# Expert weight loading: finer DMA pieces per pair and pacing of the loads in the routed-expert phase

A Trainium2 kernel in raw Bass, reviewed for correctness before it was run.

## The reference

~~~python
import numpy as np
import jax
import jax.numpy as jnp
def _softmax(x, axis=-1):
    return jax.nn.softmax(x, axis=axis)
def _gelu(x):
    return jax.nn.gelu(x, approximate=True)
def _silu(x):
    return jax.nn.silu(x)
def _sigmoid(x):
    return jax.nn.sigmoid(x)
def _layernorm(x, axis=-1, eps=1e-05):
    m = jnp.mean(x, axis=axis, keepdims=True)
    v = jnp.var(x, axis=axis, keepdims=True)
    return (x - m) / jnp.sqrt(v + eps)
def _scatter_add(tgt, idx, src, axis=0):
    return tgt.at[idx].add(src)
def _segment_sum(src, seg, n):
    return jax.ops.segment_sum(src, seg, n)
kernel_name = 'mk_flamingo_gated_d2_seqx_r4_1784e0'
def setup_inputs(seed: int=0):
    np.random.seed(seed)
    _w = jnp.asarray
    def _rec_inputs():
        import jax
        import jax.numpy as jnp
        _rk = jax.random.key(seed)
        x = -0.000125 + 0.9999 * jax.random.normal(jax.random.fold_in(_rk, 1), (4, 512, 512), jnp.float32)
        _lenS = 512 - jax.random.randint(jax.random.fold_in(_rk, 7), (4,), 0, max(1, 512 // 4) + 1, jnp.int32)
        _lenS2 = 512 - jax.random.randint(jax.random.fold_in(_rk, 8), (4,), 0, max(1, 512 // 4) + 1, jnp.int32)
        itok_BxS_13_99985 = jax.random.randint(jax.random.fold_in(_rk, 11), (4, 512), 13, 99986, jnp.int32)
        _ctx_2048P = jax.random.normal(jax.random.fold_in(_rk, 12), (4, 16, 512), jnp.float32)
        _ctx_2048c = jax.random.dirichlet(jax.random.fold_in(_rk, 512), 0.3 * jnp.ones((16,), jnp.float32), (4, 512))
        _ctx_2048t = jnp.einsum('bsk,bkd->bsd', _ctx_2048c, _ctx_2048P)
        _ctx_2048t = _ctx_2048t * jax.lax.rsqrt(jnp.mean(jnp.square(_ctx_2048t)) + 1e-12) * 0.953939
        ctx_2048 = 6.82029e-06 + 0.0200006 * (_ctx_2048t + 0.3 * jax.random.normal(jax.random.fold_in(_rk, 612), (4, 512, 512), jnp.float32))
        _g = jax.random.normal(jax.random.fold_in(_rk, 9001), (2, 2), jnp.float32)
        _g = jnp.sign(_g) * jnp.maximum(jnp.abs(_g), 1.0) + (_g == 0) * 1.0
        g_xattn = _g[0]
        g_ffn = _g[1]
        return (x, itok_BxS_13_99985, ctx_2048, g_xattn, g_ffn)
    x, itok_BxS_13_99985, ctx_2048, g_xattn, g_ffn = _rec_inputs()
    def _L0_xattn_setup():
        import jax, jax.numpy as jnp
        import numpy as np
        B, S, D = (4, 1024, 512)
        E = 4
        F = 2048 // E
        VOCAB = 25000
        key = jax.random.key(seed)
        k1, k2, k3, k4, k5 = jax.random.split(key, 5)
        hidden_states = jax.random.normal(k1, (B, S, D), dtype=jnp.float32)
        token_ids = jax.random.randint(k2, (B, S), 0, VOCAB, dtype=jnp.int64)
        Wg = jax.random.normal(k3, (E, F, D), dtype=jnp.float32) * 0.02
        Wu = jax.random.normal(k4, (E, F, D), dtype=jnp.float32) * 0.02
        Wd = jax.random.normal(k5, (E, D, F), dtype=jnp.float32) * 0.02
        return {'hidden_states': hidden_states, 'token_ids': token_ids, 'Wg': Wg, 'Wu': Wu, 'Wd': Wd}
    _L0_xattn_all = _L0_xattn_setup()
    _L0_xattn_in = {k: v for k, v in _L0_xattn_all.items() if k in ()}
    del _L0_xattn_all
    def _L0_ffn_setup():
        import jax, jax.numpy as jnp
        import numpy as np
        BLOCK = 32
        SCALE_EMAX = 127.0
        def _quantize_elem(x, ebits, mfrac, max_norm):
            ax = jnp.abs(x)
            priv = jnp.floor(jnp.log2(jnp.where(ax == 0, 1.0, ax)))
            min_exp = float(-2 ** (ebits - 1) + 2)
            priv = jnp.maximum(priv, min_exp)
            scale = jnp.exp2(priv - mfrac)
            q = jnp.round(x / scale) * scale
            return jnp.clip(q, -max_norm, max_norm)
        def _quantize_mx(x, ebits, mfrac, emax_elem, max_norm):
            shp = x.shape
            xb = x.reshape(shp[:-1] + (shp[-1] // BLOCK, BLOCK))
            amax = jnp.max(jnp.abs(xb), axis=-1, keepdims=True)
            sexp = jnp.floor(jnp.log2(jnp.where(amax == 0, 1.0, amax))) - emax_elem
            sexp = jnp.clip(sexp, -SCALE_EMAX, SCALE_EMAX)
            scale = jnp.exp2(sexp)
            q = _quantize_elem(xb / scale, ebits, mfrac, max_norm) * scale
            return q.reshape(shp)
        def _q_act(x):
            return _quantize_mx(x, 2, 3.0, 2.0, 7.5)
        def _q_w(w):
            return _quantize_mx(w, 2, 1.0, 2.0, 6.0)
        def _mx_linear(x, w):
            return jnp.einsum('bsh,oh->bso', _q_act(x), _q_w(w))
        key = jax.random.key(seed)
        k1, k2, k3, k4 = jax.random.split(key, 4)
        B, S, H, I = (1, 1024, 512, 2048)
        x = jax.random.normal(k1, (B, S, H), dtype=jnp.float32)
        w_gate = jax.random.normal(k2, (I, H), dtype=jnp.float32) * 0.02
        w_up = jax.random.normal(k3, (I, H), dtype=jnp.float32) * 0.02
        w_down = jax.random.normal(k4, (H, I), dtype=jnp.float32) * 0.02
        return {'x': x, 'w_gate': w_gate, 'w_up': w_up, 'w_down': w_down}
    _L0_ffn_all = _L0_ffn_setup()
    _L0_ffn_in = {k: v for k, v in _L0_ffn_all.items() if k in ('w_gate', 'w_up', 'w_down')}
    del _L0_ffn_all
    def _L1_xattn_setup():
        import jax, jax.numpy as jnp
        import numpy as np
        N_HEAD = 8
        key = jax.random.key(seed)
        k1, k2, k3 = jax.random.split(key, 3)
        B, D, L = (4, 256, 512)
        q = jax.random.normal(k1, (B, D, L), dtype=jnp.float32)
        k = jax.random.normal(k2, (B, D, L), dtype=jnp.float32)
        v = jax.random.normal(k3, (B, D, L), dtype=jnp.float32)
        gamma = jnp.ones((), dtype=jnp.float32)
        return {'q': q, 'k': k, 'v': v, 'gamma': gamma}
    _L1_xattn_all = _L1_xattn_setup()
    _L1_xattn_in = {k: v for k, v in _L1_xattn_all.items() if k in ('gamma',)}
    del _L1_xattn_all
    def _L1_ffn_setup():
        import jax, jax.numpy as jnp
        import numpy as np
        E, K, H, F = (64, 6, 512, 192)
        G, KG = (8, 4)
        SHARED_F = 192
        SCALE = 2.5
        T = 2 * 256
        CAP = 2 * (T * K // E)
        def _grouped_topk(logits, bias):
            scores = jax.nn.sigmoid(logits.astype(jnp.float32))
            scores_b = scores + bias[None, :]
            gs = scores_b.reshape(-1, G, E // G)
            group_scores = jnp.sum(jax.lax.top_k(gs, 2)[0], axis=-1)
            gidx = jax.lax.top_k(group_scores, KG)[1]
            rows = jnp.arange(group_scores.shape[0])[:, None]
            group_mask = jnp.zeros_like(group_scores).at[rows, gidx].set(1.0)
            score_mask = jnp.repeat(group_mask, E // G, axis=-1) > 0
            tmp = jnp.where(score_mask, scores_b, -jnp.inf)
            topk_ids = jax.lax.top_k(tmp, K)[1]
            topk_w = jnp.take_along_axis(scores, topk_ids, axis=-1)
            topk_w = topk_w / jnp.sum(topk_w, axis=-1, keepdims=True)
            return (topk_w * SCALE, topk_ids)
        def _routed_moe(x, topk_w, topk_ids, w_gate, w_up, w_down):
            Tn = x.shape[0]
            flat_e = topk_ids.reshape(-1)
            order = jnp.argsort(flat_e)
            se = flat_e[order]
            pos = jnp.arange(Tn * K) - jnp.searchsorted(se, se, side='left')
            tok = order // K
            valid = pos < CAP
            slot = jnp.where(valid, pos, CAP)
            buf = jnp.zeros((E, CAP + 1, H), x.dtype).at[se, slot].set(x[tok])[:, :CAP]
            h = jax.nn.silu(jnp.einsum('ech,ehf->ecf', buf, w_gate)) * jnp.einsum('ech,ehf->ecf', buf, w_up)
            out = jnp.einsum('ecf,efh->ech', h, w_down)
            gathered = out[se, jnp.minimum(pos, CAP - 1)] * valid.astype(x.dtype)[:, None]
            w = topk_w.reshape(-1)[order].astype(x.dtype)[:, None]
            return jax.ops.segment_sum(gathered * w, tok, num_segments=Tn)
        key = jax.random.key(seed)
        ks = jax.random.split(key, 9)
        s = 0.02
        return dict(hidden_states=jax.random.normal(ks[0], (2, 256, H), jnp.float32), gate_w=jax.random.normal(ks[1], (H, E), jnp.float32) * s, bias=jax.random.normal(ks[2], (E,), jnp.float32) * s, w_gate=jax.random.normal(ks[3], (E, H, F), jnp.float32) * s, w_up=jax.random.normal(ks[4], (E, H, F), jnp.float32) * s, w_down=jax.random.normal(ks[5], (E, F, H), jnp.float32) * s, ws_gate=jax.random.normal(ks[6], (H, SHARED_F), jnp.float32) * s, ws_up=jax.random.normal(ks[7], (H, SHARED_F), jnp.float32) * s, ws_down=jax.random.normal(ks[8], (SHARED_F, H), jnp.float32) * s)
    _L1_ffn_all = _L1_ffn_setup()
    _L1_ffn_in = {k: v for k, v in _L1_ffn_all.items() if k in ('gate_w', 'bias', 'w_gate', 'w_up', 'w_down', 'ws_gate', 'ws_up', 'ws_down')}
    del _L1_ffn_all
    return {'x': x, 'itok_BxS_13_99985': itok_BxS_13_99985, 'ctx_2048': ctx_2048, 'g_xattn': g_xattn, 'g_ffn': g_ffn, 'L0_ffn_w_gate': _L0_ffn_in['w_gate'], 'L0_ffn_w_up': _L0_ffn_in['w_up'], 'L0_ffn_w_down': _L0_ffn_in['w_down'], 'L1_xattn_gamma': _L1_xattn_in['gamma'], 'L1_ffn_gate_w': _L1_ffn_in['gate_w'], 'L1_ffn_bias': _L1_ffn_in['bias'], 'L1_ffn_w_gate': _L1_ffn_in['w_gate'], 'L1_ffn_w_up': _L1_ffn_in['w_up'], 'L1_ffn_w_down': _L1_ffn_in['w_down'], 'L1_ffn_ws_gate': _L1_ffn_in['ws_gate'], 'L1_ffn_ws_up': _L1_ffn_in['ws_up'], 'L1_ffn_ws_down': _L1_ffn_in['ws_down']}
def reference(x, itok_BxS_13_99985, ctx_2048, g_xattn, g_ffn, L0_ffn_w_gate, L0_ffn_w_up, L0_ffn_w_down, L1_xattn_gamma, L1_ffn_gate_w, L1_ffn_bias, L1_ffn_w_gate, L1_ffn_w_up, L1_ffn_w_down, L1_ffn_ws_gate, L1_ffn_ws_up, L1_ffn_ws_down):
    import jax
    import jax.numpy as jnp
    def _L0_xattn_ref(hidden_states, token_ids, Wg, Wu, Wd):
        import jax, jax.numpy as jnp
        import numpy as np
        B, S, D = (4, 1024, 512)
        E = 4
        F = 2048 // E
        VOCAB = 25000
        tokens_per_expert = VOCAB // E
        tid = jnp.clip(token_ids, 0, VOCAB - 1)
        expert_ids = jnp.minimum(tid // tokens_per_expert, E - 1)
        out = jnp.zeros_like(hidden_states)
        for e in range(E):
            g = jax.nn.silu(jnp.einsum('bsd,fd->bsf', hidden_states, Wg[e]))
            u = jnp.einsum('bsd,fd->bsf', hidden_states, Wu[e])
            y = jnp.einsum('bsf,df->bsd', g * u, Wd[e])
            out = jnp.where((expert_ids == e)[..., None], y, out)
        return out
    def _L0_ffn_ref(x, w_gate, w_up, w_down):
        import jax, jax.numpy as jnp
        import numpy as np
        BLOCK = 32
        SCALE_EMAX = 127.0
        def _quantize_elem(x, ebits, mfrac, max_norm):
            ax = jnp.abs(x)
            priv = jnp.floor(jnp.log2(jnp.where(ax == 0, 1.0, ax)))
            min_exp = float(-2 ** (ebits - 1) + 2)
            priv = jnp.maximum(priv, min_exp)
            scale = jnp.exp2(priv - mfrac)
            q = jnp.round(x / scale) * scale
            return jnp.clip(q, -max_norm, max_norm)
        def _quantize_mx(x, ebits, mfrac, emax_elem, max_norm):
            shp = x.shape
            xb = x.reshape(shp[:-1] + (shp[-1] // BLOCK, BLOCK))
            amax = jnp.max(jnp.abs(xb), axis=-1, keepdims=True)
            sexp = jnp.floor(jnp.log2(jnp.where(amax == 0, 1.0, amax))) - emax_elem
            sexp = jnp.clip(sexp, -SCALE_EMAX, SCALE_EMAX)
            scale = jnp.exp2(sexp)
            q = _quantize_elem(xb / scale, ebits, mfrac, max_norm) * scale
            return q.reshape(shp)
        def _q_act(x):
            return _quantize_mx(x, 2, 3.0, 2.0, 7.5)
        def _q_w(w):
            return _quantize_mx(w, 2, 1.0, 2.0, 6.0)
        def _mx_linear(x, w):
            return jnp.einsum('bsh,oh->bso', _q_act(x), _q_w(w))
        gate = _mx_linear(x, w_gate)
        up = _mx_linear(x, w_up)
        inter = jax.nn.silu(gate) * up
        return _mx_linear(inter, w_down)
    def _L1_xattn_ref(q, k, v, gamma):
        import jax, jax.numpy as jnp
        import numpy as np
        N_HEAD = 8
        B, Dq, Lq = q.shape
        Dv, Lk = (v.shape[-2], v.shape[-1])
        h = N_HEAD
        dq = Dq // h
        dv = Dv // h
        qh = q.reshape(B, h, dq, Lq)
        kh = k.reshape(B, h, dq, Lk)
        vh = v.reshape(B, h, dv, Lk)
        scale = 1.0 / jnp.sqrt(jnp.asarray(dq, dtype=q.dtype))
        qk = jnp.einsum('bhdq,bhdl->bhql', qh, kh) * scale
        sm = jax.nn.softmax(qk, axis=-1)
        ret = jnp.einsum('bhql,bhdl->bhdq', sm, vh)
        ret = ret.reshape(B, Dv, Lq)
        return gamma * ret
    def _L1_ffn_ref(hidden_states, gate_w, bias, w_gate, w_up, w_down, ws_gate, ws_up, ws_down):
        import jax, jax.numpy as jnp
        import numpy as np
        E, K, H, F = (64, 6, 512, 192)
        G, KG = (8, 4)
        SHARED_F = 192
        SCALE = 2.5
        T = 2 * 256
        CAP = 2 * (T * K // E)
        def _grouped_topk(logits, bias):
            scores = jax.nn.sigmoid(logits.astype(jnp.float32))
            scores_b = scores + bias[None, :]
            gs = scores_b.reshape(-1, G, E // G)
            group_scores = jnp.sum(jax.lax.top_k(gs, 2)[0], axis=-1)
            gidx = jax.lax.top_k(group_scores, KG)[1]
            rows = jnp.arange(group_scores.shape[0])[:, None]
            group_mask = jnp.zeros_like(group_scores).at[rows, gidx].set(1.0)
            score_mask = jnp.repeat(group_mask, E // G, axis=-1) > 0
            tmp = jnp.where(score_mask, scores_b, -jnp.inf)
            topk_ids = jax.lax.top_k(tmp, K)[1]
            topk_w = jnp.take_along_axis(scores, topk_ids, axis=-1)
            topk_w = topk_w / jnp.sum(topk_w, axis=-1, keepdims=True)
            return (topk_w * SCALE, topk_ids)
        def _routed_moe(x, topk_w, topk_ids, w_gate, w_up, w_down):
            Tn = x.shape[0]
            flat_e = topk_ids.reshape(-1)
            order = jnp.argsort(flat_e)
            se = flat_e[order]
            pos = jnp.arange(Tn * K) - jnp.searchsorted(se, se, side='left')
            tok = order // K
            valid = pos < CAP
            slot = jnp.where(valid, pos, CAP)
            buf = jnp.zeros((E, CAP + 1, H), x.dtype).at[se, slot].set(x[tok])[:, :CAP]
            h = jax.nn.silu(jnp.einsum('ech,ehf->ecf', buf, w_gate)) * jnp.einsum('ech,ehf->ecf', buf, w_up)
            out = jnp.einsum('ecf,efh->ech', h, w_down)
            gathered = out[se, jnp.minimum(pos, CAP - 1)] * valid.astype(x.dtype)[:, None]
            w = topk_w.reshape(-1)[order].astype(x.dtype)[:, None]
            return jax.ops.segment_sum(gathered * w, tok, num_segments=Tn)
        orig_shape = hidden_states.shape
        x = hidden_states.reshape(-1, H)
        router_logits = x @ gate_w
        topk_w, topk_ids = _grouped_topk(router_logits, bias)
        y = _routed_moe(x, topk_w, topk_ids, w_gate, w_up, w_down)
        shared = jax.nn.silu(x @ ws_gate) * (x @ ws_up) @ ws_down
        return (y + shared).reshape(orig_shape)
    x = x + jnp.tanh(g_xattn[0]) * _L0_xattn_ref(_layernorm(x, axis=-1), itok_BxS_13_99985, ctx_2048, ctx_2048, ctx_2048)
    x = x + jnp.tanh(g_ffn[0]) * _L0_ffn_ref(_layernorm(x, axis=-1), L0_ffn_w_gate, L0_ffn_w_up, L0_ffn_w_down)
    x = x + jnp.tanh(g_xattn[1]) * _L1_xattn_ref(_layernorm(x, axis=-1), ctx_2048, ctx_2048, L1_xattn_gamma)
    x = x + jnp.tanh(g_ffn[1]) * _L1_ffn_ref(_layernorm(x, axis=-1), L1_ffn_gate_w, L1_ffn_bias, L1_ffn_w_gate, L1_ffn_w_up, L1_ffn_w_down, L1_ffn_ws_gate, L1_ffn_ws_up, L1_ffn_ws_down)
    return x
_drawn_inputs = setup_inputs
def setup_inputs(seed=0):
    import zlib
    import numpy as np
    out = dict(_drawn_inputs(seed))
    spreads = {'g_ffn': (-1.0, 0.6)}
    factors = {'L1_ffn_gate_w': 3.294,
     'L1_ffn_bias': 5.593,
     'L1_ffn_w_gate': 3.209,
     'L1_ffn_w_up': 3.143,
     'L1_ffn_w_down': 3.15}
    for name, (base, spread) in spreads.items():
        noise = np.random.default_rng([zlib.crc32(name.encode()), seed]).standard_normal(out[name].shape)
        drawn = base * np.exp(spread * noise) if base else spread * noise
        out[name] = jnp.asarray(drawn.astype(out[name].dtype))
    for name, factor in factors.items():
        out[name] = (out[name] * factor).astype(out[name].dtype)
    return out
~~~

## The kernel before

This version passed the check below.

Parts that the change does not touch are left out, as marked.

~~~python
from contextlib import ExitStack, contextmanager
import numpy as np
import concourse.bass as bass
from concourse import mybir
F32 = mybir.dt.float32
BF16 = mybir.dt.bfloat16
FP8 = mybir.dt.float8e4
F32R = mybir.dt.float32r
I32 = mybir.dt.int32
I16 = mybir.dt.int16
ALU = mybir.AluOpType
ACT = mybir.ActivationFunctionType
AX = mybir.AxisListType
P = 128
D = 512
B, S = 4, 512
T = B * S
NT = T // P
KD = D // P
EPS = 1e-5
VOCAB = 25000
E0 = 4
SLOTS = NT + E0 - 1
BOUNDS = [VOCAB // E0 * e for e in range(1, E0)]
I0 = 2048
KI = I0 // P
BLK = 32
EXP_MASK = 0x7F800000
EXP_MASK16 = EXP_MASK >> 16
W_MAGIC = 1.5 * 2.0 ** 22
W_TOP = 1.5
W_LOW = 0.25
A_SHIFT = 4
A_TOP = 1.875 / 2 ** A_SHIFT
HEADS = 8
DH = D // HEADS
E1, TOPK, F1 = 64, 6, 192
GROUPS, TOPG = 8, 4
PERG = E1 // GROUPS
CAP = 2 * (2 * 256 * TOPK // E1)
ROUTE_SCALE = 2.5
FR = F1 - P
ARENA_COLS = 14 * 1024
ROWS = T + CAP
RW = D + E1
# ... lines 46 to 49 left out
def stand(eng):
    eng.nop(nofuse=True)
class Steps:
    def __init__(self, eng, sem, done=0):
        self.eng, self.sem, self.fixed = eng, sem, done
        self.turn, self.per = None, 0
    def link(self, ins, plain=False):
        ins.then_inc(self.sem, 1)
        self.fixed += 1
# ... lines 59 to 71 left out
def build(nc, x, ids, ctx, g_xattn, g_ffn, w_gate, w_up, w_down, gamma, gate_w, bias,
# ... lines 73 to 76 left out
    slot_in = nc.dram_tensor("slot_in", [SLOTS * P, D], F32, kind="Internal").ap()
    slot_out = nc.dram_tensor("slot_out", [SLOTS * P, D], F32, kind="Internal").ap()
    rows = nc.dram_tensor("rows", [ROWS, RW], F32, kind="Internal").ap()
    with ExitStack() as st:
        def sb(name, shape, dt=F32):
            return st.enter_context(nc.sbuf_tensor(name, shape, dt))
        def sem(name):
            return st.enter_context(nc.semaphore(name))
# ... lines 85 to 90 left out
        X = sb("X", [P, NT, D])
        CT = sb("CT", [P, B, KD, S])
        SLAB = sb("SLAB", [P, 48 * 256])
        XNT = sb("XNT", [P, KD, T])
# ... lines 95 to 109 left out
        whole = [place.enter_context(nc.sbuf_tensor("ARENA", [P, ARENA_COLS], F32))]
# ... lines 111 to 116 left out
        WGT = SLAB[:, 0:4096].bitcast(BF16).rearrange("p (k i) -> p k i", k=KD)
        WUT = SLAB[:, 4096:8192].bitcast(BF16).rearrange("p (k i) -> p k i", k=KD)
        WDT = SLAB[:, 8192:12288].bitcast(BF16).rearrange("p (k d) -> p k d", k=KI)
        PS = st.enter_context(nc.psum_tensor("PS", [P, 8 * 512], F32))
# ... lines 121 to 144 left out
        HR = 5
# ... lines 146 to 206 left out
        with nc.Block() as block:
# ... lines 208 to 284 left out
            def _(dve):
# ... lines 286 to 289 left out
                own.link(dve.tensor_copy(tid, bank(0)[:, 0:NT]))
                for n, low in enumerate(BOUNDS):
                    own.link(dve.tensor_scalar(ge[:, n, :], tid, float(low), None, ALU.is_ge))
                own.link(dve.tensor_scalar(hot[:, :, 0], tid, float(BOUNDS[0]), None, ALU.is_lt))
# ... lines 294 to 340 left out
                def scales(n):
                    dve.wait_ge(w_in[n % 2], 48 * (n // 2) + 48)
                    dve.tensor_reduce(wmax, blocks(wraw[:, n % 2, :]), AX.X, ALU.max, apply_absolute_value=True).then_inc(wmax_ready, 1)
                    dve.wait_ge(wmax_ready, n + 1)
                    dve.tensor_scalar(wm[:, n % 4, :].bitcast(I16), wmax.bitcast(I16)[:, 1::2], EXP_MASK16, None,
# ... lines 346 to 406 left out
            def _(pe):
# ... lines 408 to 417 left out
                hot_flat = hot.rearrange("p i e -> p (i e)")
                pe.matmul(bank(1)[:, 0:NT * E0], below[:, :], hot_flat, start=True, stop=True).then_inc(counted, 1)
                pe.matmul(bank(2)[:, 0:NT * E0], ones_b[:, :], hot_flat, start=True, stop=True).then_inc(counted, 1)
                for t in range(8):
                    turn_ctx(t)
# ... lines 423 to 481 left out
            def _(act):
# ... lines 483 to 507 left out
                def weights(n):
                    act.wait_ge(wq_turned, n + 1)
                    src = bank(6, 2).bitcast(BF16).rearrange("p (m k s) -> p m k s", m=4, k=KD)
                    cols = slice(n * P, n * P + P)
                    act.activation(WGT[:, :, cols], src[:, 0], ACT.Copy)
                    act.activation(WUT[:, :, cols], src[:, 1], ACT.Copy)
                    r = n % 4
                    act.activation(WDT[:, 4 * (n // 4):4 * (n // 4) + 4, r * P:(r + 1) * P], src[:, 2], ACT.Copy).then_inc(wq_out, 1)
                normal_h(0)
                ht(0)
# ... lines 518 to 544 left out
        HI = I0 // 2
        NBH, NBI = D // BLK, HI // BLK
# ... lines 547 to 553 left out
        QT = arena(D, BF16).rearrange("p (r d) -> p r d", r=2)
# ... lines 555 to 559 left out
        IT = arena(I0 // 2, BF16)
# ... lines 561 to 568 left out
        MX_INV = float((254 - A_SHIFT) << 23)
# ... lines 570 to 572 left out
        with nc.Block() as block:
# ... lines 574 to 637 left out
            def _(dve):
                own = steps(dve, "dve")
                def enter(i, r, count):
# ... lines 641 to 643 left out
                    own.link(dve.scalar_tensor_tensor(out=one(X, i), in0=one(yg, i), scalar=tgate[:, 0:1], in1=one(X, i),
                                                      op0=ALU.mult, op1=ALU.add), plain=True)
                    own.link(dve.bn_stats(st1[:, par, :], one(X, i)), plain=True)
                    dve.bn_aggr(mv1[:, par, :], st1[:, par, :]).then_inc(x1_ready, 1)
                def measure_h(i, par):
# ... lines 649 to 651 left out
                    own.link(dve.tensor_scalar(hn, one(X, i), mv1[:, par, 0:1], rs1[:, par:par + 1], ALU.subtract, ALU.mult))
                    own.link(dve.tensor_reduce(hmax, blocks(hn), AX.X, ALU.max, apply_absolute_value=True))
                    own.link(dve.tensor_scalar(hm[:, par, :].bitcast(I32), hmax.bitcast(I32), EXP_MASK, None, ALU.bitwise_and))
                    dve.tensor_scalar(hinv.bitcast(I32), hm[:, par, :].bitcast(I32), -1.0, MX_INV, ALU.mult, ALU.add).then_inc(hinv_ready, 1)
                def cast_h(i):
                    dve.wait_ge(hy_ready, i + 1)
                    need(dve, qh_ready, i)
                    stand(dve)
                    dve.tensor_scalar(hc, hy, A_TOP, -A_TOP, ALU.min, ALU.max, saturate=False).then_inc(hc_ready, 1)
                def product(i, c, par):
                    dve.wait_ge(gsil_ready, i * 4 + (c + 1))
# ... lines 663 to 666 left out
                def measure_i(i, h, par):
                    dve.wait_ge(inter_ready, i * 4 + (2 * h + 2))
                    need(dve, iq_ready, i * 2 + (h - 3))
                    need(dve, iy_ready, i * 2 + (h - 1))
                    own.link(dve.tensor_reduce(imax, blocks(inter[:, par, h, :]), AX.X, ALU.max, apply_absolute_value=True))
                    own.link(dve.tensor_scalar(im[:, par, h, :].bitcast(I32), imax.bitcast(I32), EXP_MASK, None, ALU.bitwise_and))
                    dve.tensor_scalar(iinv[:, h, :].bitcast(I32), im[:, par, h, :].bitcast(I32), -1.0, MX_INV,
                                      ALU.mult, ALU.add).then_inc(iinv_ready, 1)
                def cast_i(i, h):
                    dve.wait_ge(iy_ready, i * 2 + (h + 1))
                    need(dve, iq_ready, i * 2 + (h - 1))
                    stand(dve)
                    dve.tensor_scalar(ic[:, h, :], iy[:, h, :], A_TOP, -A_TOP, ALU.min, ALU.max, saturate=False).then_inc(ic_ready, 1)
                def leave(i):
                    dve.wait_ge(down_done, i + 1)
                    own.link(dve.scalar_tensor_tensor(out=one(X, i), in0=bank(7), scalar=tgate[:, 5:6], in1=one(X, i),
                                                      op0=ALU.mult, op1=ALU.add), plain=True)
                    dve.bn_stats(one(stats, i), one(X, i)).then_inc(x2_ready, 1)
                for i in range(2):
# ... lines 686 to 717 left out
            def _(pe):
                def turn_h(i, par):
# ... lines 720 to 724 left out
                    last.then_inc(qh_turned, 1)
                def gate_up(i, c, par):
                    pe.wait_ge(qt_out, i + 1)
                    need(pe, inter_ready, i * 4 + (c - 1))
# ... lines 729 to 733 left out
                def turn_i(i, h, par):
# ... lines 735 to 739 left out
                    last.then_inc(it_turned, 1)
                def down(i):
                    need(pe, x2_ready, i)
                    for h in range(2):
# ... lines 744 to 747 left out
                def step(i, par):
                    if live(i, 0):
                        gate_up(i, 0, par)
                        gate_up(i, 1, par)
                    if live(i, -1):
                        turn_i(i - 1, 0, 1 - par)
                    if live(i, 0):
                        gate_up(i, 2, par)
                        gate_up(i, 3, par)
                    if live(i, -1):
                        turn_i(i - 1, 1, 1 - par)
                    if live(i, 1):
                        turn_h(i + 1, 1 - par)
                    if live(i, -1):
                        down(i - 1)
                turn_h(0, 0)
                walk(pe, step, 2, (NT - 4) // 2, NT + 1)
            @block.scalar
            def _(act):
                def qt(i, par):
                    act.wait_ge(qh_turned, i + 1)
                    need(act, gu_done, i * 4 - 4)
                    act.activation(QT[:, par, :], bank(4).bitcast(BF16)[:, 0:D], ACT.Copy).then_inc(qt_out, 1)
                def silu(i, c):
                    act.wait_ge(gu_done, i * 4 + (c + 1))
                    need(act, inter_ready, i * 4 + (c - 1))
                    act.activation(gsil[:, c % 2, :], bank(c % 2), ACT.Silu, scale=float(2 ** A_SHIFT)).then_inc(gsil_ready, 1)
                def it(i, h):
                    act.wait_ge(it_turned, i * 2 + (h + 1))
                    need(act, down_done, i)
                    act.activation(IT[:, HI * h:HI * (h + 1)], bank(5 + h).bitcast(BF16), ACT.Copy).then_inc(it_out, 1)
                def step(i, par):
                    if live(i, 0):
                        silu(i, 0)
                        silu(i, 1)
                    if live(i, -1):
                        it(i - 1, 0)
                    if live(i, 0):
                        silu(i, 2)
                        silu(i, 3)
                    if live(i, 1):
                        qt(i + 1, 1 - par)
                    if live(i, -1):
                        it(i - 1, 1)
                qt(0, 0)
                walk(act, step, 2, (NT - 4) // 2, NT + 1)
        k_in = [sem(f"k_in{r}") for r in range(4)]
        stats2_ready, rstd2_ready, q_ready, s_done, max_ready, e_ready, rec_ready = (
            sem(n) for n in ("stats2_ready", "rstd2_ready", "q_ready", "s_done", "max_ready", "e_ready", "rec_ready"))
        p_turned, pt0_out, pt1_out, rec_spread, rec_out = (
            sem(n) for n in ("p_turned", "pt0_out", "pt1_out", "rec_spread", "rec_out"))
        pv_done, pv_scaled, x_added, x3_ready = (sem(n) for n in ("pv_done", "pv_scaled", "x_added", "x3_ready"))
        ew_in = [(sem(f"ew_in{r}"), 0) for r in range(4)] + [(c_in[r], 16) for r in range(1, 4)]
        place.close()
        place = ExitStack()
        whole[0] = place.enter_context(nc.sbuf_tensor("ARENA4", [P, ARENA_COLS], F32))
        used[0] = 0
        keys4 = arena(4 * D).rearrange("p (r d) -> p r d", r=4)
        qn = arena(2 * D).rearrange("p (r d) -> p r d", r=2)
        prob = arena(8 * D).rearrange("p (r h d) -> p r h d", r=4, h=2)
        PT = [[xnt_flat[:, (2 * h + r) * 4 * D:(2 * h + r + 1) * 4 * D].rearrange("p (k d) -> p k d", k=KD) for r in range(2)]
              for h in range(2)]
        nmax = arena(8).rearrange("p (r h) -> p r h", h=2)
        esum = arena(16).rearrange("p (r h c) -> p r h c", r=2, h=2)
        rec = arena(16).rearrange("p (r h c) -> p r h c", r=2, h=2)
        rec_sb = arena(2 * D).rearrange("p (r d) -> p r d", r=2)
        pv_sb = arena(2 * D).rearrange("p (r d) -> p r d", r=2)
        SCALE = 1.0 / DH ** 0.5
        CH = D // P
        STEPS4 = NT * CH
        PW = 7
        EGU, ED = 4 * KD * F1, 3 * D
        x_flat = X[:, :, :].rearrange("p i d -> p (i d)")
        ct_flat = CT[:, :, :, :].rearrange("p b k s -> p (b k s)")
        spots = [(SLAB[:, 0:EGU], SLAB[:, EGU:EGU + ED]),
                 (SLAB[:, EGU + ED:2 * EGU + ED], SLAB[:, 2 * EGU + ED:2 * EGU + 2 * ED]),
                 (SLAB[:, 2 * EGU + 2 * ED:3 * EGU + 2 * ED], x_flat[:, 0:ED]),
                 (x_flat[:, ED:ED + EGU], x_flat[:, ED + EGU:2 * ED + EGU]),
                 (xnt_flat[:, 0:EGU], xnt_flat[:, EGU:EGU + ED]),
                 (ct_flat[:, 0:EGU], ct_flat[:, EGU:EGU + ED]),
                 (ct_flat[:, EGU + ED:2 * EGU + ED], x_flat[:, 2 * ED + EGU:3 * ED + EGU])]
        ew_gate_v = ew_gate.rearrange("e (p k) f -> p e (k f)", p=P)
        ew_up_v = ew_up.rearrange("e (p k) f -> p e (k f)", p=P)
        ew_down_v = ew_down.rearrange("(t n) f d -> t (n f) d", n=2).rearrange("t (p m) d -> p t (m d)", m=3)
        def hidden_product(pe, places, gate_up, part, rhs):
            for k in range(KD):
                for n in ((0,), (0, 1), (1,))[part]:
                    cols, dst = (slice(P, F1), places[part][n * FR:(n + 1) * FR]) if part == 1 else (slice(0, P), places[part])
                    last = pe.matmul(dst, gate_up[:, n, k, cols], rhs(k), start=(k == 0), stop=(k == KD - 1))
            return last
        def load_pair(sp, t):
            gate_up, down = spots[t % PW]
            halves = gate_up.rearrange("p (n g w) -> p n g w", n=2, g=2)
            sp.dma_start(halves[:, :, 0, :], ew_gate_v[:, 2 * t:2 * t + 2, :]).then_inc(ew_in[t % PW][0], 16)
            sp.dma_start(halves[:, :, 1, :], ew_up_v[:, 2 * t:2 * t + 2, :]).then_inc(ew_in[t % PW][0], 16)
            sp.dma_start(down, ew_down_v[:, t, :]).then_inc(ew_in[t % PW][0], 16)
        with nc.Block() as block:
            @block.sync
            def _(sp):
                for i in range(4):
                    sp.dma_start(keys4[:, i, :], ctx_v[:, i, :]).then_inc(k_in[i], 16)
                for t in range(2):
                    load_pair(sp, t)
                for i in range(4, NT):
                    sp.wait_ge(s_done, CH * (i - 3))
                    sp.dma_start(keys4[:, i % 4, :], ctx_v[:, i, :]).then_inc(k_in[i % 4], 16)
            @block.gpsimd
            def _(pool):
                own = steps(pool, "pool")
                def deviations(tiles):
                    own.link(pool.tensor_scalar(rstd[:, tiles], mv[:, tiles, 1], EPS, None, ALU.add))
                    own.link(pool.tensor_tensor(rstd[:, tiles], rstd[:, tiles],
                                                neg_half[:, 0:1].to_broadcast([P, tiles.stop - tiles.start]), ALU.pow))
                    pool.tensor_scalar(rstd[:, tiles], rstd[:, tiles], SCALE, None, ALU.mult).then_inc(rstd2_ready, 1)
                pool.wait_ge(stats2_ready, 1)
                deviations(slice(0, 4))
                pool.wait_ge(stats2_ready, 2)
                deviations(slice(4, NT))
                for i in range(NT):
                    pool.wait_ge(pv_scaled, i + 1)
                    pool.tensor_tensor(X[:, i, :], X[:, i, :], pv_sb[:, i % 2, :], ALU.add).then_inc(x_added, 1)
            @block.vector
            def _(dve):
                for i in range(NT):
                    last = dve.bn_aggr(mv[:, i, :], stats[:, i, :])
                    if i in (3, NT - 1):
                        last.then_inc(stats2_ready, 1)
                def queries(i):
                    dve.wait_ge(rstd2_ready, 1 if i < 4 else 2)
                    need(dve, s_done, CH * (i - 1))
                    dve.tensor_scalar(qn[:, i % 2, :], X[:, i, :], mv[:, i, 0:1], rstd[:, i:i + 1],
                                      ALU.subtract, ALU.mult).then_inc(q_ready, 1)
                def largest(s):
                    dve.wait_ge(s_done, s + 1)
                    need(dve, e_ready, s - 3)
                    dve.tensor_reduce(nmax[:, s % 4, :], bank(2 * (s % 2), 2).rearrange("p (h d) -> p h d", h=2), AX.X, ALU.max,
                                      negate=True).then_inc(max_ready, 1)
                def inverse(i):
                    dve.wait_ge(e_ready, CH * i + CH)
                    need(dve, rec_spread, i - 1)
                    dve.reciprocal(rec[:, i % 2].rearrange("p h c -> p (h c)"),
                                   esum[:, i % 2].rearrange("p h c -> p (h c)")).then_inc(rec_ready, 1)
                def pt1(s):
                    i, c = s // CH, s % CH
                    dve.wait_ge(p_turned, 2 * s + 2)
                    if c == 0:
                        need(dve, pv_done, i - 1)
                    dve.tensor_copy(PT[1][i % 2][:, :, c * P:(c + 1) * P],
                                    bank(5).rearrange("p (k d) -> p k d", k=KD)).then_inc(pt1_out, 1)
                def scaled(i):
                    dve.wait_ge(pv_done, i + 1)
                    dve.wait_ge(rec_out, i + 1)
                    need(dve, x_added, i - 1)
                    dve.tensor_tensor(pv_sb[:, i % 2, :], rec_sb[:, i % 2, :], bank(6 + i % 2), ALU.mult).then_inc(pv_scaled, 1)
                def measured(i):
                    dve.wait_ge(x_added, i + 1)
                    dve.bn_stats(stats[:, i, :], X[:, i, :]).then_inc(x3_ready, 1)
                queries(0)
                for s in range(STEPS4 + 8):
                    i, c = s // CH, s % CH
                    if s < STEPS4:
                        if c == 1 and i + 1 < NT:
                            queries(i + 1)
                        largest(s)
                    if 2 <= s < STEPS4 + 2:
                        pt1(s - 2)
                    if c == 0 and 1 <= i <= NT:
                        inverse(i - 1)
                    if c == 2 and i >= 2 and i - 2 < NT:
                        scaled(i - 2)
                    if c == 3 and i >= 2 and i - 2 < NT:
                        measured(i - 2)
            @block.tensor
            def _(pe):
                def scores(s):
                    i, c = s // CH, s % CH
                    if c == 0:
                        pe.wait_ge(k_in[i % 4], 16 * (i // 4) + 16)
                        pe.wait_ge(q_ready, i + 1)
                    need(pe, e_ready, s - 1)
                    for h in range(2):
                        rows_h = slice(h * DH, h * DH + DH)
                        last = pe.matmul(bank(2 * (s % 2) + h), qn[rows_h, i % 2, c * P:(c + 1) * P], keys4[rows_h, i % 4, :],
                                         start=True, stop=True)
                    last.then_inc(s_done, 1)
                def turn_p(s):
                    pe.wait_ge(e_ready, s + 1)
                    for h, out_before in enumerate((pt0_out, pt1_out)):
                        need(pe, out_before, s)
                        if h == 0:
# ... lines 938 to 941 left out
                def spread_rec(i):
                    pe.wait_ge(rec_ready, i + 1)
                    pe.wait_ge(pt0_out, min(CH * (i + 1) + 1, STEPS4))
                    for c in range(CH):
                        for h in range(2):
                            last = pe.matmul(bank(4)[h * DH:h * DH + DH, c * P:(c + 1) * P],
                                             rec[:, i % 2, h, c:c + 1].to_broadcast([P, DH]), ident[:, :], start=True, stop=True)
                    last.then_inc(rec_spread, 1)
                def values(i, k):
# ... lines 951 to 1012 left out
        whole[0] = place.enter_context(nc.sbuf_tensor("ARENA5", [P, ARENA_COLS], F32))
        BIG = 1e30
        used[0] = 0
        NE = NT * E1
# ... lines 1017 to 1026 left out
        SEC = E1 + 2
        GEC = GROUPS + TOPG
# ... lines 1029 to 1049 left out
        GCH = T // D
        with nc.Block() as block:
            @block.sync
            def _(sp):
# ... lines 1054 to 1068 left out
                for i in range(NT):
                    sp.wait_ge(acc_ready, i + 1)
                    sp.dma_start(out_v[:, i, :], accb[:, i % 2, :]).then_inc(acc_stored[i % 2], 16)
                    if i == 3:
                        load_pair(sp, 2)
                    if i == 13:
                        load_pair(sp, 3)
                sp.wait_ge(sgu_done, 2 * GCH)
                load_pair(sp, 4)
                sp.wait_ge(rw_stored, 16)
                sp.wait_ge(spare_stored, 32)
# ... lines 1080 to 1258 left out
                shared_up(1, 0)
                turn_keys(1)
                shared_up(1, 1)
                for g in range(1, GCH):
                    if g + 1 < GCH:
                        shared_up(g + 1, 0)
                    shared_down(g)
                    if g + 1 < GCH:
                        shared_up(g + 1, 1)
                pe.wait_ge(list_ready, 1)
                pe.transpose(bank(3)[0:CAP, 0:E1], lists, ident[0:E1, 0:E1]).then_inc(list_turned, 1)
            @block.scalar
            def _(act):
                def columns_out(g):
                    for i in range(4 * g, 4 * g + 4):
                        act.wait_ge(xn_turned, i + 1)
                        act.activation(XNT[:, :, i * P:(i + 1) * P], bank(i % 2).rearrange("p (k s) -> p k s", k=KD), ACT.Copy).then_inc(xnt_out, 1)
                def logits_out(t):
                    act.wait_ge(lg_done, t + 1)
                    act.activation(lgb[:, t, :], bank(2), ACT.Copy).then_inc(lg_out, 1)
                def scores_out(t):
                    act.wait_ge(lg_turned, t + 1)
                    act.activation(scores_sb[:, 8 * t:8 * t + 8, :].rearrange("p (h n) e -> p h n e", h=2),
                                   bank(3).rearrange("p (n h e) -> p h n e", h=2, e=E1), ACT.Sigmoid).then_inc(score_ready, 1)
                columns_out(0)
                columns_out(1)
                logits_out(0)
                columns_out(2)
                scores_out(0)
                columns_out(3)
                logits_out(1)
                scores_out(1)
                act.wait_ge(spare_stored, 32)
                def shared_hidden(g, halves=(0, 1)):
                    for m in halves:
                        act.wait_ge(sgu_done, 2 * g + m + 1)
                        need(act, hs_ready, 2 * g)
                        if m == 0:
                            act.activation(ssil[:, 0, :], bank(0), ACT.Silu).then_inc(ssil_ready, 1)
                            act.activation(ub[:, 0, :], bank(1), ACT.Copy).then_inc(ub_ready, 1)
                        else:
                            act.activation(ssil[0:FR, 1, :], bank(6)[0:FR, :], ACT.Silu).then_inc(ssil_ready, 1)
                            act.activation(ub[0:FR, 1, :], bank(6)[FR:2 * FR, :], ACT.Copy).then_inc(ub_ready, 1)
                def shared_out(g):
                    for n in range(4):
                        i = 4 * g + n
                        act.wait_ge(sd_done, i + 1)
                        need(act, acc_ready, i - 1)
                        act.activation(sh[:, n % 2, :], bank(4 + i % 2), ACT.Copy, scale=tgate[:, 3:4]).then_inc(sh_ready, 1)
                def keys_out(h):
                    act.wait_ge(key_turned, h + 1)
                    act.activation(keys[:, h * T // 2:(h + 1) * T // 2], bank(2, 2)[0:E1, :], ACT.Copy).then_inc(key_out, 1)
                for r in range(4):
                    act.wait_ge(xn_stored[r], XN0 + 16 * NT // 8)
                shared_hidden(0)
                keys_out(0)
                shared_out(0)
                shared_hidden(1, (0,))
                keys_out(1)
                shared_hidden(1, (1,))
                for g in range(1, GCH):
                    shared_out(g)
                    if g + 1 < GCH:
                        shared_hidden(g + 1)
        GR, OR, PAIRS = 8, 6, E1 // 2
        g_in6 = [sem(f"gathered{r}") for r in range(GR)]
        row_turned, bt_out, gu6_done, sil6_ready, h6_ready, h6_turned, ht6_out, y6_done, o_ready, added = (
            sem(n) for n in ("row_turned", "bt_out", "gu6_done", "sil6_ready", "h6_ready", "h6_turned", "ht6_out", "y6_done",
                             "o_ready", "added"))
        used[0] = 0
        xg = arena(GR * RW).rearrange("p (r d) -> p r d", r=GR)
        bT = arena(2 * KD * CAP).rearrange("p (r k c) -> p r k c", r=2, k=KD)
        sg = arena(2 * F1).rearrange("p (r f) -> p r f", r=2)
        h6 = arena(4 * F1).rearrange("p (r n f) -> p r n f", r=2, n=2)
        hT6 = arena(2 * 3 * CAP).rearrange("p (r m c) -> p r m c", r=2, m=3)
        ob = arena(OR * D).rearrange("p (r d) -> p r d", r=OR)
        def gate_up_of(e):
            return spots[e // 2 % PW][0][:, 2 * KD * F1 * (e % 2):2 * KD * F1 * (e % 2 + 1)].rearrange("p (n k f) -> p n k f", n=2, k=KD)
        def down_of(t):
            return spots[t % PW][1].rearrange("p (m d) -> p m d", m=3)
        with nc.Block() as block:
            @block.sync
            def _(sp):
                for t in range(5, PAIRS):
                    need(sp, y6_done, t - PW + 1)
                    load_pair(sp, t)
            @block.gpsimd
            def _(pool):
                def gather(e):
                    need(pool, row_turned, e - GR + 1)
                    need(pool, h6_ready, e - GR + 1)
                    pool.indirect_dma_start(xg[0:CAP, e % GR, :], None, rows,
                                            bass.IndirectOffsetOnAxis(ap=idx[0:CAP, e:e + 1], axis=0)).then_inc(g_in6[e % GR], 16)
                def add(e):
                    need(pool, added, e * 16)
                    pool.wait_ge(o_ready, e + 1)
                    pool.indirect_dma_start(out, bass.IndirectOffsetOnAxis(ap=idx[0:CAP, e:e + 1], axis=0),
                                            ob[0:CAP, e % OR, :], None, compute_op=ALU.add).then_inc(added, 16)
                for e in range(GR):
                    gather(e)
                for e in range(E1):
                    add(e)
                    if e + GR < E1:
                        gather(e + GR)
                pool.wait_ge(added, 16 * E1)
            @block.tensor
            def _(pe):
                def turn_rows(e):
                    pe.wait_ge(g_in6[e % GR], 16 * (e // GR) + 16)
                    need(pe, bt_out, e - 1)
                    for k in range(KD):
                        last = pe.transpose(bank(e % 2)[:, k * CAP:(k + 1) * CAP], xg[0:CAP, e % GR, k:D:KD], ident[0:CAP, 0:CAP])
                    last.then_inc(row_turned, 1)
                def gate_up6(e):
                    pe.wait_ge(bt_out, e + 1)
                    landed, behind = ew_in[e // 2 % PW]
                    pe.wait_ge(landed, behind + 48 * (e // 2 // PW + 1))
                    need(pe, h6_ready, e - 1)
                    for k in range(KD):
                        last = pe.matmul(bank(2 + e % 2)[0:CAP, 0:2 * F1].rearrange("p (n f) -> p n f", n=2), bT[:, e % 2, k, :],
                                         gate_up_of(e)[:, :, k, :], start=(k == 0), stop=(k == KD - 1))
                    last.then_inc(gu6_done, 1)
                def turn_h6(t):
                    pe.wait_ge(h6_ready, 2 * t + 2)
                    need(pe, ht6_out, t - 1)
                    for m in range(3):
                        last = pe.transpose(bank(6 + t % 2)[:, m * CAP:(m + 1) * CAP], h6[0:CAP, t % 2, :, m:F1:3], ident[0:CAP, 0:CAP])
                    last.then_inc(h6_turned, 1)
                def down6(t):
                    pe.wait_ge(ht6_out, t + 1)
                    need(pe, o_ready, 2 * t)
                    for m in range(3):
                        for n in range(2):
                            half = slice(n * DH, n * DH + DH)
                            last = pe.matmul(bank(4 + n)[0:CAP, :], hT6[half, t % 2, m, :], down_of(t)[half, m, :],
                                             start=(m == 0), stop=(m == 2))
                    last.then_inc(y6_done, 1)
                turn_rows(0)
                turn_rows(1)
                gate_up6(0)
                turn_rows(2)
                gate_up6(1)
                turn_rows(3)
                for t in range(PAIRS):
                    if t + 1 < PAIRS:
                        gate_up6(2 * t + 2)
                        gate_up6(2 * t + 3)
                    turn_h6(t)
                    if t + 2 < PAIRS:
                        turn_rows(2 * t + 4)
                        turn_rows(2 * t + 5)
                    down6(t)
            @block.scalar
            def _(act):
                def bt(e):
                    act.wait_ge(row_turned, e + 1)
                    need(act, gu6_done, e - 1)
                    act.activation(bT[:, e % 2].rearrange("p k c -> p (k c)"), bank(e % 2)[:, 0:KD * CAP], ACT.Copy).then_inc(bt_out, 1)
                def silu6(e):
                    act.wait_ge(gu6_done, e + 1)
                    need(act, h6_ready, e - 1)
                    act.activation(sg[0:CAP, e % 2, :], bank(2 + e % 2)[0:CAP, 0:F1], ACT.Silu).then_inc(sil6_ready, 1)
                bt(0)
                bt(1)
                silu6(0)
                bt(2)
                silu6(1)
                bt(3)
                for t in range(PAIRS):
                    if t + 1 < PAIRS:
                        silu6(2 * t + 2)
                        silu6(2 * t + 3)
                    if t + 2 < PAIRS:
                        bt(2 * t + 4)
                        bt(2 * t + 5)
            @block.vector
            def _(dve):
                def hidden(e):
                    t = e // 2
                    dve.wait_ge(sil6_ready, e + 1)
                    if e % 2 == 0:
                        need(dve, h6_turned, t - 1)
                    dve.scalar_tensor_tensor(out=h6[0:CAP, t % 2, e % 2, :], in0=bank(2 + e % 2)[0:CAP, F1:2 * F1],
                                             scalar=xg[0:CAP, e % GR, D + e:D + e + 1], in1=sg[0:CAP, e % 2, :],
                                             op0=ALU.mult, op1=ALU.mult).then_inc(h6_ready, 1)
                def hidden_columns(t):
                    dve.wait_ge(h6_turned, t + 1)
                    need(dve, y6_done, t - 1)
                    dve.tensor_copy(hT6[:, t % 2].rearrange("p m c -> p (m c)"), bank(6 + t % 2)[:, 0:3 * CAP]).then_inc(ht6_out, 1)
                def result(e):
                    dve.wait_ge(y6_done, e // 2 + 1)
                    need(dve, added, (e - OR + 1) * 16)
                    dve.tensor_copy(ob[0:CAP, e % OR, :], bank(4 + e % 2)[0:CAP, :]).then_inc(o_ready, 1)
                hidden(0)
                hidden(1)
                for t in range(PAIRS):
                    if t + 1 < PAIRS:
                        hidden(2 * t + 2)
                    hidden_columns(t)
                    if t + 1 < PAIRS:
                        hidden(2 * t + 3)
                    result(2 * t)
                    result(2 * t + 1)
INS = ["x", "itok_BxS_13_99985", "ctx_2048", "g_xattn", "g_ffn", "L0_ffn_w_gate", "L0_ffn_w_up", "L0_ffn_w_down",
       "L1_xattn_gamma", "L1_ffn_gate_w", "L1_ffn_bias", "L1_ffn_w_gate", "L1_ffn_w_up", "L1_ffn_w_down",
       "L1_ffn_ws_gate", "L1_ffn_ws_up", "L1_ffn_ws_down"]
def kernel(**inputs):
    import concourse.bacc as bacc
    from concourse.bass_utils import run_bass_kernel_spmd
    nc = bacc.Bacc("TRN2", target_bir_lowering=False, num_devices=1)
    arrays, args = {}, []
    for name in INS:
        a = np.ascontiguousarray(np.atleast_1d(inputs[name]))
        arrays[f"in_{name}"] = a
        args.append(nc.dram_tensor(f"in_{name}", a.shape, mybir.dt.from_np(a.dtype), kind="ExternalInput").ap())
    args.append(nc.dram_tensor("out", (ROWS, D), F32, kind="ExternalOutput").ap())
# ... lines 1475 to 1478 left out
~~~

## The change

Each expert pair's weights now arrive as six smaller DMAs instead of three: gate and up per expert, and the down weights in two halves. In the routed-expert block, the sync engine holds each new piece until the piece four places earlier has landed. At most about four weight pieces should then be outstanding, so that row gathers and scatter-adds are not queued behind long weight transfers. The tensor engine's wait is raised from 48 to 96 per pair to match.

~~~diff
--- before.py
+++ after.py
@@ -834,14 +834,22 @@
                 for n in ((0,), (0, 1), (1,))[part]:
                     cols, dst = (slice(P, F1), places[part][n * FR:(n + 1) * FR]) if part == 1 else (slice(0, P), places[part])
                     last = pe.matmul(dst, gate_up[:, n, k, cols], rhs(k), start=(k == 0), stop=(k == KD - 1))
             return last
-        def load_pair(sp, t):
+        DEEP = 4
+        def load_pair(sp, t, paced=False):
             gate_up, down = spots[t % PW]
-            halves = gate_up.rearrange("p (n g w) -> p n g w", n=2, g=2)
-            sp.dma_start(halves[:, :, 0, :], ew_gate_v[:, 2 * t:2 * t + 2, :]).then_inc(ew_in[t % PW][0], 16)
-            sp.dma_start(halves[:, :, 1, :], ew_up_v[:, 2 * t:2 * t + 2, :]).then_inc(ew_in[t % PW][0], 16)
-            sp.dma_start(down, ew_down_v[:, t, :]).then_inc(ew_in[t % PW][0], 16)
+            quarters = gate_up.rearrange("p (n g w) -> p n g w", n=2, g=2)
+            halves = down.rearrange("p (n w) -> p n w", n=2)
+            down_v = ew_down_v.rearrange("p t (n w) -> p t n w", n=2)
+            parts = [(quarters[:, n, g, :], (ew_gate_v, ew_up_v)[g][:, 2 * t + n, :]) for n in range(2) for g in range(2)] + \
+                [(halves[:, n, :], down_v[:, t, n, :]) for n in range(2)]
+            for n, (dst, src) in enumerate(parts):
+                if paced:
+                    ahead = 6 * t + n - DEEP
+                    landed, behind = ew_in[ahead // 6 % PW]
+                    sp.wait_ge(landed, behind + 96 * (ahead // 6 // PW) + 16 * (ahead % 6) + 16)
+                sp.dma_start(dst, src).then_inc(ew_in[t % PW][0], 16)
         with nc.Block() as block:
             @block.sync
             def _(sp):
                 for i in range(4):
@@ -1340,9 +1348,9 @@
             @block.sync
             def _(sp):
                 for t in range(5, PAIRS):
                     need(sp, y6_done, t - PW + 1)
-                    load_pair(sp, t)
+                    load_pair(sp, t, True)
             @block.gpsimd
             def _(pool):
                 def gather(e):
                     need(pool, row_turned, e - GR + 1)
@@ -1371,9 +1379,9 @@
                     last.then_inc(row_turned, 1)
                 def gate_up6(e):
                     pe.wait_ge(bt_out, e + 1)
                     landed, behind = ew_in[e // 2 % PW]
-                    pe.wait_ge(landed, behind + 48 * (e // 2 // PW + 1))
+                    pe.wait_ge(landed, behind + 96 * (e // 2 // PW + 1))
                     need(pe, h6_ready, e - 1)
                     for k in range(KD):
                         last = pe.matmul(bank(2 + e % 2)[0:CAP, 0:2 * F1].rearrange("p (n f) -> p n f", n=2), bT[:, e % 2, k, :],
                                          gate_up_of(e)[:, :, k, :], start=(k == 0), stop=(k == KD - 1))
~~~

## The check

The check is the build for the chip, then a run in the instruction-level simulator with its race detector on. The run must end, and the outputs must be finite and agree with the reference within bounds. The ways it can end:

A. it passes
B. a data race: two accesses to the same memory (SBUF, PSUM or DRAM) that nothing orders, a PSUM bank conflict among them
C. a semaphore race: a wait that different increments can meet, or an increment or clear that is not ordered with a wait and can change what the wait sees
D. deadlock or hang: instructions wait on each other for ever, whether the build finds the cycle, the simulator stops, or the run times out
E. NaN or inf turns up in an output or on the way
F. wrong values: finite, but they differ from the reference by more than the check allows
G. a read of memory that was never written or still holds another tile's data, or an access out of bounds
H. the build refuses the kernel: no space, an operand or instruction that the hardware rules do not allow, or a check of the builder such as low-precision accumulation
I. the chip stops the program with an error

## The review, before the run

**Layout of the pieces.** `gate_up` is 4·4·192 = 3072 columns. `quarters` views it as (n, g, w) with w = 768.
- `quarters[:, n, g, :]` receives `[:, 2*t+n, :]` of the gate or up view, which is also [128, 768]. The old `halves[:, :, g, :]` wrote the same bytes, and `gate_up_of(e)` still finds gate then up for each expert.
- `down` has 1536 columns. Both sides split into two runs of 768, and the (m d) axis of `ew_down_v` is contiguous. Shapes and dtypes match, and all six parts cover the pair exactly once.

**Full-pair count.** Six DMAs at 16 give 96. `gate_up6` waits for `behind + 96 * (e // 2 // PW + 1)`.
- Pairs 0 to 4 are loaded unpaced through the same function, so they also give 96 each.
- The three reused `c_in` semaphores keep their offset of 16.
- This wait needs every increment issued so far on that semaphore, so completion order does not matter. `down6` follows it through `ht6_out`.

**Reuse of a spot.** `need(sp, y6_done, t - PW + 1)` still precedes every piece of pair t. Pair t−7 has therefore been consumed before its spot is overwritten. Its next increments also come after the PE wait for pair t−7.

**Deadlock.** A paced wait only names a DMA that SP issued four pieces earlier.
- For t=5, n=0, `ahead` = 26, which is pair 4, piece 2. The target is 16 + 0 + 32 + 16 = 64.
- For t=5, n=4, `ahead` = 30, which is pair 5, piece 0. The target is 32.
- For t=11, n=0, `ahead` = 62, which is pair 10, piece 2, second use of `ew_in[3]`. The target is 96 + 48 = 144.
- Every target is reachable without any later SP instruction, so nothing hangs.

**The paced wait itself.** This place deserves the least trust: `sp.wait_ge(landed, behind + 96 * (ahead // 6 // PW) + 16 * (ahead % 6) + 16)`. It waits for an intermediate value of a semaphore that six DMAs share, while later pieces on the same semaphore are already in flight.
- At t=5, n=0, all six DMAs of pair 4 have been issued unpaced on `c_in[1]`, which can climb from 16 to 112. The wait asks for 64, or three completions out of six. Nothing orders those six, so any three, or partial counts from all six, can meet it.
- At t=5, n=4, pieces 0 to 3 of pair 5 are all on `c_in[2]`, and a wait for 32 can be met by any one of them.
- The pattern repeats for every later pair. Only `ahead % 6 == 5` asks for a pair's full total.

The formula assumes that pieces complete in issue order. The Trainium skill's page "DMA: Bandwidth & Descriptors" says that DMAs from one issuing engine do not complete in FIFO order, and that two in-flight DMAs sharing a semaphore can fill each other's counts. It recommends one semaphore per in-flight slot.

Several semaphores in the rest of the kernel follow that rule: `k_in` has four semaphores, `g_in6` has eight, and `acc_stored[i % 2]` alternates. `ew_in` was previously waited on only at full totals.

The early release does no damage to data, because no buffer is protected by the paced wait. `y6_done` and the 96 count carry the real ordering. Values should therefore be right in simulation. The ambiguity of the wait is itself what a semaphore race check reports. It would pass only if the detector treated one queue's DMAs as completing in order, or ignored waits on which no access depends.

**Other points.** PSUM, arithmetic and the gather and scatter paths are untouched. The largest weight count is 480, below the 1024 that `added` already reaches. The new DMAs read no memory that was left unwritten. Access patterns have two plain dimensions and 3 KiB runs, so a build refusal is unlikely.

A 0.17, B 0.03, C 0.74, D 0.02, E 0.005, F 0.01, G 0.01, H 0.01, I 0.005

Forecast: C

## The result

The version failed with a semaphore race.

~~~text
SemaphoreRace: SP (I-8576) waits for semaphore $104 c_in1 >= 64, which can be met by SP (I-7733) (incremented it to 32), SP (I-7734) (incremented it to 48), SP (I-7735) (incremented it to 64) and also by SP (I-7736) (incremented it to 80), SP (I-7737) (incremented it to 96), SP (I-7738) (incremented it to 112): on hardware the wait may pass after either.
~~~

## The repair

A later version passed the same check. Against the failing version:

~~~diff
--- before.py
+++ after.py
@@ -829,32 +829,27 @@
         ew_gate_v = ew_gate.rearrange("e (p k) f -> p e (k f)", p=P)
         ew_up_v = ew_up.rearrange("e (p k) f -> p e (k f)", p=P)
         ew_down_v = ew_down.rearrange("(t n) f d -> t (n f) d", n=2).rearrange("t (p m) d -> p t (m d)", m=3)
         def hidden_product(pe, places, gate_up, part, rhs):
             for k in range(KD):
                 for n in ((0,), (0, 1), (1,))[part]:
                     cols, dst = (slice(P, F1), places[part][n * FR:(n + 1) * FR]) if part == 1 else (slice(0, P), places[part])
                     last = pe.matmul(dst, gate_up[:, n, k, cols], rhs(k), start=(k == 0), stop=(k == KD - 1))
             return last
-        DEEP = 4
-        def load_pair(sp, t, paced=False):
+        def load_pair(sp, t, read=None, used_up=None):
             gate_up, down = spots[t % PW]
-            quarters = gate_up.rearrange("p (n g w) -> p n g w", n=2, g=2)
-            halves = down.rearrange("p (n w) -> p n w", n=2)
-            down_v = ew_down_v.rearrange("p t (n w) -> p t n w", n=2)
-            parts = [(quarters[:, n, g, :], (ew_gate_v, ew_up_v)[g][:, 2 * t + n, :]) for n in range(2) for g in range(2)] + \
-                [(halves[:, n, :], down_v[:, t, n, :]) for n in range(2)]
-            for n, (dst, src) in enumerate(parts):
-                if paced:
-                    ahead = 6 * t + n - DEEP
-                    landed, behind = ew_in[ahead // 6 % PW]
-                    sp.wait_ge(landed, behind + 96 * (ahead // 6 // PW) + 16 * (ahead % 6) + 16)
-                sp.dma_start(dst, src).then_inc(ew_in[t % PW][0], 16)
+            for n in range(2):
+                need(sp, read, 2 * (t - PW) + n + 1)
+                for g, view in enumerate((ew_gate_v, ew_up_v)):
+                    dst = gate_up[:, KD * F1 * (2 * n + g):KD * F1 * (2 * n + g + 1)]
+                    sp.dma_start(dst, view[:, 2 * t + n, :]).then_inc(ew_in[t % PW][0], 16)
+            need(sp, used_up, t - PW + 1)
+            sp.dma_start(down, ew_down_v[:, t, :]).then_inc(ew_in[t % PW][0], 16)
         with nc.Block() as block:
             @block.sync
             def _(sp):
                 for i in range(4):
                     sp.dma_start(keys4[:, i, :], ctx_v[:, i, :]).then_inc(k_in[i], 16)
                 for t in range(2):
                     load_pair(sp, t)
                 for i in range(4, NT):
                     sp.wait_ge(s_done, CH * (i - 3))
@@ -1342,20 +1337,19 @@
         ob = arena(OR * D).rearrange("p (r d) -> p r d", r=OR)
         def gate_up_of(e):
             return spots[e // 2 % PW][0][:, 2 * KD * F1 * (e % 2):2 * KD * F1 * (e % 2 + 1)].rearrange("p (n k f) -> p n k f", n=2, k=KD)
         def down_of(t):
             return spots[t % PW][1].rearrange("p (m d) -> p m d", m=3)
         with nc.Block() as block:
             @block.sync
             def _(sp):
                 for t in range(5, PAIRS):
-                    need(sp, y6_done, t - PW + 1)
-                    load_pair(sp, t, True)
+                    load_pair(sp, t, gu6_done, y6_done)
             @block.gpsimd
             def _(pool):
                 def gather(e):
                     need(pool, row_turned, e - GR + 1)
                     need(pool, h6_ready, e - GR + 1)
                     pool.indirect_dma_start(xg[0:CAP, e % GR, :], None, rows,
                                             bass.IndirectOffsetOnAxis(ap=idx[0:CAP, e:e + 1], axis=0)).then_inc(g_in6[e % GR], 16)
                 def add(e):
                     need(pool, added, e * 16)
@@ -1374,19 +1368,19 @@
                 def turn_rows(e):
                     pe.wait_ge(g_in6[e % GR], 16 * (e // GR) + 16)
                     need(pe, bt_out, e - 1)
                     for k in range(KD):
                         last = pe.transpose(bank(e % 2)[:, k * CAP:(k + 1) * CAP], xg[0:CAP, e % GR, k:D:KD], ident[0:CAP, 0:CAP])
                     last.then_inc(row_turned, 1)
                 def gate_up6(e):
                     pe.wait_ge(bt_out, e + 1)
                     landed, behind = ew_in[e // 2 % PW]
-                    pe.wait_ge(landed, behind + 96 * (e // 2 // PW + 1))
+                    pe.wait_ge(landed, behind + 80 * (e // 2 // PW + 1))
                     need(pe, h6_ready, e - 1)
                     for k in range(KD):
                         last = pe.matmul(bank(2 + e % 2)[0:CAP, 0:2 * F1].rearrange("p (n f) -> p n f", n=2), bT[:, e % 2, k, :],
                                          gate_up_of(e)[:, :, k, :], start=(k == 0), stop=(k == KD - 1))
                     last.then_inc(gu6_done, 1)
                 def turn_h6(t):
                     pe.wait_ge(h6_ready, 2 * t + 2)
                     need(pe, ht6_out, t - 1)
                     for m in range(3):
~~~

## Which parts matter

Each of these was run through the same check:

- only the part of the repair at lines 1383 to 1383 (from `pe.wait_ge(landed, behind + 96 * (e // 2 // PW + 1))`) of the failing version: failed with a semaphore race, as before
- the repair without its part at lines 1383 to 1383 (from `pe.wait_ge(landed, behind + 96 * (e // 2 // PW + 1))`) of the failing version: deadlocked ("DeadlockException: Deadlock detected! / simulate(): machine quiescent with 29 timeline(s) still parked — deadlock: /   core 0 I-10656: parked on SemWait { wait: SyncWait { sync_type: semaphore, id: 243, ant_name: Some("gu6_done"), wait_mode: sem_ge_imm, wait_value: Some(1), wait_reg: None }, receive_overhead_ns: 8 }")

## Why

**The fault.** All six DMAs of one weight pair increment a single semaphore in `load_pair`: `sp.dma_start(dst, src).then_inc(ew_in[t % PW][0], 16)`. The paced branch then waits for a partial count on that semaphore: `sp.wait_ge(landed, behind + 96 * (ahead // 6 // PW) + 16 * (ahead % 6) + 16)`. The formula treats the count as the index of the last piece landed, so it assumes that pieces finish in issue order. Nothing in the code orders them.

**How the message arises.** The first paced call is t=5, n=0 of `for t in range(5, PAIRS)`.
- `ahead` = 6·5 + 0 − 4 = 26, which is pair 4, piece 2.
- `ew_in[4]` is `(c_in[1], 16)`, so the target is 16 + 0 + 32 + 16 = 64. The tool reports this as `c_in1 >= 64`.
- By then `load_pair(sp, 4)` in the previous block has issued all six pieces. In program order they raise the count to 32, 48, 64, 80, 96 and 112, the six values in the message.
- A count of 64 therefore means three pieces' worth of increments, from whichever pieces finish first. The tool lists the first three and also the last three as able to meet it.
- The SP lines shown after that call wait on `rw_stored` and `spare_stored`, not on `c_in1`.

For t=5, n=0 to 5, `ahead % 6` runs 2, 3, 4, 5, 0, 1, and the same cycle recurs for each later pair. Only n=3 asks for a full total. At n=4 the wait is for one completion with four pieces of that pair issued. The message names one wait; the other ambiguous ones follow from the arithmetic and were not reported.

**What the repair does.** It deletes `DEEP`, the `paced` argument and the paced wait. SP no longer waits on a weight semaphore in this loop. The remaining wait shown on these semaphores, in `gate_up6`, asks for a pair's full total, which needs every piece. This cures the race rather than hiding it, at the price of the throttle.

**Line 1383.** The change from 96 to 80 does not remove the fault: alone, it failed with the same kind of race. It is bookkeeping for the new piece count, four gate/up DMAs plus one down DMA, 5 · 16 = 80.

Without it the repair deadlocks. In code order, PE's `gate_up6(0)` waits for 96 on `ew_in[0]` before it can increment `gu6_done`. Pair 0 supplies only 80. The next increments on that semaphore come from pair 7, and SP reaches those only after `need(sp, read, 2 * (t - PW) + n + 1)`, which at t=7, n=0 asks for `gu6_done` ≥ 1. ACT's `silu6(0)` waits for the same value. PE is thus the holder. The message does not say whether I-10656 is the SP or the ACT wait.

**Parts aimed at something else.** Releasing gate/up spots by `gu6_done` and the down spot by `y6_done` replaces the earlier `need(sp, y6_done, t - PW + 1)`, which was already safe. Rejoining the down halves into one DMA changes the piece count and size, not the order of completion.

**Not settled.** No run separates deleting the wait from the rest of the repair. A smaller repair would keep six pieces and 96 and drop only the paced wait (not run). Pacing could also be kept with one semaphore per in-flight piece (not run).

## On a chip

The early release should not corrupt data on a chip. The Trainium skill's page "DMA: Bandwidth & Descriptors" says an intermediate count does not tell which bytes have landed, so the wait can pass early, but in the code shown no buffer relies on it: spot reuse is held by `y6_done` and PE waits for the full 96. The harm would be looser pacing than the formula promises (not run).

## The review in hindsight

The review was right, and its deciding step was to put numbers into the paced wait. It worked out "For t=5, n=0, `ahead` = 26", arrived at 64 on `c_in[1]`, and noted that the semaphore "can climb from 16 to 112" with all six DMAs already issued. The tool later named exactly that wait, with six increments that take the count up to 112.

It kept two questions apart: whether an early release could damage a buffer (no, because of `y6_done` and 96), and whether the wait had a single meaning (no). That separation led it to C rather than to a data race or a pass. Comparing the wait with `gate_up6`, which asks only for full totals, showed why the semaphore had been sound until a partial wait was added. No real flaw shows in the argument.

## What to carry to other kernels

When a change splits one load into several DMAs on a shared semaphore, list every wait on that semaphore and ask whether its value needs all the increments issued so far. A wait for a partial count with later DMAs already in flight that nothing orders after the counted ones is a semaphore race, even if no buffer depends on it. To wait for one particular DMA, give it its own semaphore and wait for its full increment, as the Trainium skill's "DMA: Bandwidth & Descriptors" page advises for in-flight slots. When the number of DMAs per group changes, change the consumer's total with it: here a wait for 96 with five DMAs per pair deadlocked.
